# Retiming of the spiking residual attention kernel: spike scaling moved to GpSimd, mask check split into quarters, batch-0 tail reordered

A Trainium2 kernel in raw Bass, reviewed for correctness before it was run.

## The reference

~~~python
import numpy as np
import jax
import jax.numpy as jnp
def _softmax(x, axis=-1):
    return jax.nn.softmax(x, axis=axis)
def _gelu(x):
    return jax.nn.gelu(x, approximate=True)
def _silu(x):
    return jax.nn.silu(x)
def _sigmoid(x):
    return jax.nn.sigmoid(x)
def _layernorm(x, axis=-1, eps=1e-05):
    m = jnp.mean(x, axis=axis, keepdims=True)
    v = jnp.var(x, axis=axis, keepdims=True)
    return (x - m) / jnp.sqrt(v + eps)
def _scatter_add(tgt, idx, src, axis=0):
    return tgt.at[idx].add(src)
def _segment_sum(src, seg, n):
    return jax.ops.segment_sum(src, seg, n)
kernel_name = 'mk_cond_resid_d2_seqx_r2_a6ed5a'
def setup_inputs(seed: int=0):
    np.random.seed(seed)
    _w = jnp.asarray
    def _rec_inputs():
        import jax
        import jax.numpy as jnp
        _rk = jax.random.key(seed)
        x = -0.0003929 + 0.9999 * jax.random.normal(jax.random.fold_in(_rk, 1), (2, 2048, 512), jnp.float32)
        _lenS = 2048 - jax.random.randint(jax.random.fold_in(_rk, 7), (2,), 0, max(1, 2048 // 4) + 1, jnp.int32)
        _lenS2 = 2048 - jax.random.randint(jax.random.fold_in(_rk, 8), (2,), 0, max(1, 2048 // 4) + 1, jnp.int32)
        cond_1024 = jax.random.uniform(jax.random.fold_in(_rk, 11), (2, 512), jnp.float32, 0.0, 0.999994)
        _validS = jnp.arange(2048)[None, :] < _lenS[:, None]
        _validS2 = jnp.arange(2048)[None, :] < _lenS2[:, None]
        _causal = jnp.tril(jnp.ones((2048, 2048), dtype=bool))
        mask_SxS_bk0 = jnp.logical_not(jnp.broadcast_to(_validS[0:1, :], (2048, 2048)))
        return (x, cond_1024, mask_SxS_bk0)
    x, cond_1024, mask_SxS_bk0 = _rec_inputs()
    def _L0_cond_setup():
        import jax, jax.numpy as jnp
        import numpy as np
        DT = 0.001
        T_SUBSTEPS = 4
        key = jax.random.key(seed)
        k1, k2 = jax.random.split(key)
        inputs = jax.random.normal(k1, (32, 256, 512), dtype=jnp.float32)
        initial_state = jax.random.uniform(k2, (32, 512), dtype=jnp.float32)
        return {'inputs': inputs, 'initial_state': initial_state}
    _L0_cond_all = _L0_cond_setup()
    _L0_cond_in = {k: v for k, v in _L0_cond_all.items() if k in ()}
    del _L0_cond_all
    def _L1_cond_setup():
        import jax, jax.numpy as jnp
        import numpy as np
        B, T, D, H = (2, 1024, 512, 16)
        E = D // H
        key = jax.random.key(seed)
        ks = jax.random.split(key, 7)
        s = 1.0 / np.sqrt(D)
        return {'x': jax.random.normal(ks[0], (B, T, D), dtype=jnp.float32), 't': jax.random.normal(ks[1], (B, D), dtype=jnp.float32), 'mask': jnp.tril(jnp.ones((T, T), dtype=bool)), 'Wq': jax.random.normal(ks[2], (D, D), dtype=jnp.float32) * s, 'Wk': jax.random.normal(ks[3], (D, D), dtype=jnp.float32) * s, 'Wv': jax.random.normal(ks[4], (D, D), dtype=jnp.float32) * s, 'Wt': jax.random.normal(ks[5], (D, D), dtype=jnp.float32) * s, 'Wo': jax.random.normal(ks[6], (D, D), dtype=jnp.float32) * s}
    _L1_cond_all = _L1_cond_setup()
    _L1_cond_in = {k: v for k, v in _L1_cond_all.items() if k in ('Wq', 'Wk', 'Wv', 'Wt', 'Wo')}
    del _L1_cond_all
    return {'x': x, 'cond_1024': cond_1024, 'mask_SxS_bk0': mask_SxS_bk0, 'L1_cond_Wq': _L1_cond_in['Wq'], 'L1_cond_Wk': _L1_cond_in['Wk'], 'L1_cond_Wv': _L1_cond_in['Wv'], 'L1_cond_Wt': _L1_cond_in['Wt'], 'L1_cond_Wo': _L1_cond_in['Wo']}
def reference(x, cond_1024, mask_SxS_bk0, L1_cond_Wq, L1_cond_Wk, L1_cond_Wv, L1_cond_Wt, L1_cond_Wo):
    import jax
    import jax.numpy as jnp
    def _L0_cond_ref(inputs, initial_state):
        import jax, jax.numpy as jnp
        import numpy as np
        DT = 0.001
        T_SUBSTEPS = 4
        rates = jax.nn.relu(inputs) * DT
        def step(voltage, rate_t):
            spikes = voltage
            for _ in range(T_SUBSTEPS):
                voltage = voltage + rate_t
                spikes = jnp.floor(voltage)
                voltage = voltage - spikes
            return (voltage, spikes)
        _, all_spikes = jax.lax.scan(step, initial_state, jnp.swapaxes(rates, 0, 1))
        return jnp.swapaxes(all_spikes, 0, 1) / DT
    def _L1_cond_ref(x, t, mask, Wq, Wk, Wv, Wt, Wo):
        import jax, jax.numpy as jnp
        import numpy as np
        B, T, D, H = (2, 1024, 512, 16)
        E = D // H
        b, seq, d = x.shape
        h, e = (H, d // H)
        q = (x @ Wq.T).reshape(b, seq, h, e).transpose(0, 2, 1, 3)
        k = (x @ Wk.T).reshape(b, seq, h, e).transpose(0, 2, 1, 3)
        v = (x @ Wv.T).reshape(b, seq, h, e).transpose(0, 2, 1, 3)
        tp = (t @ Wt.T).reshape(b, h, e)
        a = jnp.einsum('bhe,bhse->bhs', tp, q)
        qmod = jnp.einsum('bhs,bhse->bhe', a, q)
        qmod = jnp.broadcast_to(qmod[:, :, None, :], (b, h, seq, e))
        scores = jnp.einsum('bhte,bhse->bhts', qmod, k) / jnp.sqrt(jnp.asarray(e, x.dtype))
        neg = jnp.asarray(jnp.finfo(scores.dtype).min, scores.dtype)
        scores = jnp.where(mask, scores, neg)
        attn = jax.nn.softmax(scores, axis=-1)
        o = jnp.einsum('bhts,bhse->bhte', attn, v)
        o = o.transpose(0, 2, 1, 3).reshape(b, seq, d)
        return o @ Wo.T
    x = x + _L0_cond_ref(x, cond_1024)
    x = x + _L1_cond_ref(x, cond_1024, mask_SxS_bk0, L1_cond_Wq, L1_cond_Wk, L1_cond_Wv, L1_cond_Wt, L1_cond_Wo)
    return x
_drawn_inputs = setup_inputs
def setup_inputs(seed=0):
    import zlib
    import numpy as np
    out = dict(_drawn_inputs(seed))
    spreads = {}
    factors = {}
    for name, (base, spread) in spreads.items():
        noise = np.random.default_rng([zlib.crc32(name.encode()), seed]).standard_normal(out[name].shape)
        drawn = base * np.exp(spread * noise) if base else spread * noise
        out[name] = jnp.asarray(drawn.astype(out[name].dtype))
    for name, factor in factors.items():
        out[name] = (out[name] * factor).astype(out[name].dtype)
    return out
~~~

## The kernel before

This version passed the check below.

Parts that the change does not touch are left out, as marked.

~~~python
import concourse.bass as bass
from concourse import mybir
from contextlib import ExitStack
def spiking_residual_attention(nc, x, cond, mask, wq, wk, wv, wt, wo, out, FORCE=None):
    fp32 = mybir.dt.float32
    i32 = mybir.dt.int32
    u8 = mybir.dt.uint8
    ALU = mybir.AluOpType
    ACT = mybir.ActivationFunctionType
    AX = mybir.AxisListType.X
    B, SEQ, D = x.shape
    H = 16
    E = D // H
    P = 128
    G = D // P
    SUB = 4
    CHUNK = 512
    NC = SEQ // CHUNK
    TPC = CHUNK // P
    NT = SEQ // P
    HG = P // E
    SLAB = 32
    SLOTS = NC + 2
    DT = 0.001
    PER_SPIKE = 999.99993896484375
    SCALE = float(E) ** -0.5
    NEG = -3.4028234663852886e38
    ARENA = 12970
# ... lines 29 to 33 left out
    row0_words = mask[0:1, :].bitcast(i32)
    def w_rows(w):
        return w.rearrange("(j p) d -> p j d", p=P)
    ctx = ExitStack()
    with ctx:
        def sb(name, shape, dt=fp32):
            return ctx.enter_context(nc.sbuf_tensor(name, shape, dt))
        def pb(name):
            return ctx.enter_context(nc.psum_tensor(name, [P, 512], fp32))
        def sem(name):
            return ctx.enter_context(nc.semaphore(name))
# ... lines 45 to 55 left out
        U = sb("U", [P, G, B, SLAB])
# ... lines 57 to 100 left out
        PATH = 2 * CHUNK + 2
# ... lines 102 to 124 left out
        ps_tp = pM[:, 0:8].rearrange("p (j b) -> p j b", b=B)
        ps_U = pM[:, 8:136].rearrange("p (k b h) -> p k b h", k=G, b=B)
        ps_q = pM[:, 136:152].rearrange("p (j h) -> p j h", j=G)
        ps_w = pM[:, 152:216].rearrange("p (k h) -> p k h", k=G)
        ps_rows = pM[:, 0:P]
        ps_cols = pM[:, P:2 * P].rearrange("p (j h) -> p j h", j=G)
        ps_comb = pM[:, 256:384].rearrange("p (k h) -> p k h", k=G)
        ps_mrow = pM[0:1, 384:512]
        ps_mcol = pAP[:, 384:385]
        ps_tot = pAP[:, 385:386]
        ps_bad = pAP[:, 386:387]
        def chunk_slot(b, c):
            return (b * NC + c) % SLOTS
        USE_WT, USE_WQ, USE_WV, USE_WO = 0, G, 2 * G, 3 * G + TPC
        def use_back(k):
            return 3 * G if k == 0 else 4 * G + k * TPC
        def hm_b():
            return headmask[:, 0:HG].unsqueeze(1).to_broadcast([P, G, HG])
        def hm_slab():
# ... lines 144 to 191 left out
        s_condT = sem("s_condT")
        s_vinit = sem("s_vinit")
        s_tcol = sem("s_tcol")
        s_xin = [sem(f"s_xin{i}") for i in range(B * NC)]
        s_wt = sem("s_wt")
        s_wq = sem("s_wq")
        s_wk = sem("s_wk")
        s_wv = sem("s_wv")
        s_wo = sem("s_wo")
        s_mask = sem("s_mask")
        s_mrow = sem("s_mrow")
        s_out = sem("s_out")
        s_pin = sem("s_pin")
        s_rate = sem("s_rate")
        s_xT = sem("s_xT")
        s_tp = sem("s_tp")
        s_tpd = sem("s_tpd")
        s_Up = sem("s_Up")
        s_U = sem("s_U")
# ... lines 211 to 251 left out
        s_same = sem("s_same")
        s_path = sem("s_path")
        s_abv = sem("s_abv")
        s_cnt = sem("s_cnt")
        s_hot = sem("s_hot")
        s_rs = sem("s_rs")
        s_rst = sem("s_rst")
        s_late = sem("s_late")
        s_spk = sem("s_spk")
        s_yp = sem("s_yp")
        s_orow = sem("s_orow")
        s_add = sem("s_add")
        s_add2 = sem("s_add2")
        s_xor = sem("s_xor")
        s_xs = sem("s_xs")
        s_gd = sem("s_gd")
        s_vd = sem("s_vd")
        s_dve = sem("s_dve")
        s_badp = sem("s_badp")
        UNITS = B * NC * G
        with nc.Block() as block:
            @block.sync
            def _(sp):
                def load_x(b, c):
                    sp.dma_start(xn[:, b * NT + c * TPC:b * NT + (c + 1) * TPC, :],
                                 x_t[b, :, c * TPC:(c + 1) * TPC, :]).then_inc(s_xin[b * NC + c], 16)
                sp.dma_start(cond_rows, cond.rearrange("b (g p) -> (b g) p", p=P)).then_inc(s_cond, 16)
                load_x(0, 0)
                sp.dma_start(wstage, w_rows(wt)).then_inc(s_wt, 16)
                sp.dma_start(wq_sb, w_rows(wq)).then_inc(s_wq, 16)
                load_x(0, 1)
                sp.dma_start(row0, row0_words.to_broadcast([P, SEQ // 4])).then_inc(s_mrow, 16)
                for c in range(NC):
                    sp.dma_start(mask0[slab(c), :], mask[0:1, c * CHUNK:(c + 1) * CHUNK]
                                 .to_broadcast([SLAB, CHUNK])).then_inc(s_mrow, 16)
                sp.dma_start(wk_sb[:, :, :], w_rows(wk)).then_inc(s_wk, 16)
                sp.dma_start(masks, mask_words).then_inc(s_mask, 16)
                load_x(0, 2)
                load_x(0, 3)
                sp.wait_ge(s_bk, USE_WT + G)
                sp.dma_start(wstage, w_rows(wv)).then_inc(s_wv, 16)
                sp.wait_ge(s_bk, USE_WV + G)
                sp.dma_start(wstage, w_rows(wo)).then_inc(s_wo, 16)
                sp.wait_ge(s_xs, 1)
                for c in range(NC):
                    load_x(1, c)
                for b in range(B):
                    for q in range(NC):
# ... lines 300 to 308 left out
            def _(pool):
                nc.gpsimd.memset(ident[:, :], 0.0).then_inc(s_const, 1)
                pool.wait_ge(s_const, 1)
                nc.gpsimd.affine_select(out=ident[:, :], in_=ident[:, :], compare_op=ALU.not_equal, fill=1.0,
                                        base=0, pattern=[[-1, P]], channel_multiplier=1).then_inc(s_const, 1)
                nc.gpsimd.memset(ones[:, :], 1.0).then_inc(s_const, 1)
                nc.gpsimd.iota(left_ii, pattern=[[-1, CHUNK + 1]], base=CHUNK, channel_multiplier=0).then_inc(s_iota, 1)
                pool.wait_ge(s_iota, 1)
                nc.gpsimd.tensor_copy(left, left_ii).then_inc(s_steps, 1)
                nc.gpsimd.memset(headmask[:, :], 0.0)
                nc.gpsimd.memset(U[:, :, :, :], 0.0)
                nc.gpsimd.memset(vec[:, :, :, :], 0.0)
                nc.gpsimd.memset(below1[:, :], -BELOW1)
                nc.gpsimd.memset(w_sb[:, :, :], 0.0).then_inc(s_const, 1)
                pool.wait_ge(s_const, 4)
                nc.gpsimd.memset(headmask[:, 0:HG], 1.0).then_inc(s_const, 1)
                pool.wait_ge(s_const, 5)
                nc.gpsimd.affine_select(out=headmask[:, 0:HG], in_=headmask[:, 0:HG], compare_op=ALU.is_ge, fill=0.0,
                                        base=0, pattern=[[-E, HG]], channel_multiplier=1).then_inc(s_const, 1)
                pool.wait_ge(s_const, 6)
                nc.gpsimd.affine_select(out=headmask[:, 0:HG], in_=headmask[:, 0:HG], compare_op=ALU.is_gt, fill=0.0,
                                        base=E, pattern=[[E, HG]], channel_multiplier=-1).then_inc(s_const, 1)
                def fill(b):
                    if b == 0:
                        pool.wait_ge(s_condT, 1)
                    else:
                        pool.wait_ge(s_pp, b)
                    nc.gpsimd.memset(prob, NEG).then_inc(s_neg, 1)
                def add_rows(b):
                    pool.wait_ge(s_orow, b + 1)
                    for t in range(NT):
                        if b == 0 or t % 2 == 0:
                            nc.gpsimd.tensor_tensor(xn[:, b * NT + t, :], xn[:, b * NT + t, :], orow,
                                                    ALU.add).then_inc(s_add, 1)
                def unit_rates(b, c):
                    for g in range(G):
                        u = (b * NC + c) * G + g
                        pool.wait_ge(s_hot, u + 1)
                        nc.gpsimd.tensor_tensor(spikes[:, g, :], spikes[:, g, :], rate2[:, g, 0:2 * CHUNK:2],
                                                ALU.mult).then_inc(s_rs, 1)
                def unit_spikes(b, c):
                    for g in range(G):
                        u = (b * NC + c) * G + g
                        pool.wait_ge(s_xT, u + 1)
                        pool.wait_ge(s_spk, u + 1)
                        xs = xT[:, chunk_slot(b, c), g, :]
                        nc.gpsimd.tensor_tensor(xs, xs, spikes[:, g, :], ALU.add).then_inc(s_x1T, 1)
                fill(0)
                for b in range(B):
                    for c in range(NC):
                        unit_rates(b, c)
                        unit_spikes(b, c)
                        if (b, c) == (1, 2):
                            fill(1)
                add_rows(0)
                add_rows(1)
            @block.scalar
            def _(act):
                def bank_evict(use, dst):
                    act.wait_ge(s_bk, use + 1)
                    nc.scalar.copy(dst, pbk[use % 2][:, :]).then_inc(s_bkout, 1)
# ... lines 370 to 372 left out
                def unit_evict(b, c):
                    for g in range(G):
# ... lines 375 to 384 left out
                        if g == 0 and b * NC + c == SLOTS - 3:
                            act.wait_ge(s_tp, 1)
                        nc.scalar.copy(xT[:, chunk_slot(b, c), g, :], pin[u % 2][:, :]).then_inc(s_xT, 1)
                act.wait_ge(s_const, 5)
                def unit_count(b, c):
                    for g in range(G):
                        u = (b * NC + c) * G + g
# ... lines 392 to 398 left out
                def unit_rstar(b, c):
                    for g in range(G):
# ... lines 401 to 403 left out
                        if u:
                            act.wait_ge(s_rst, u)
                        nc.scalar.activation(above, spikes[:, g, :], ACT.Copy,
                                             accum_out=rstar[:, b * NC + c, g:g + 1]).then_inc(s_rst, 1)
                def back_evict(b, c):
                    for t in range(TPC):
                        bank_evict(use_back(b * NC + c) + t, xn[:, b * NT + c * TPC + t, :])
                def A_evict(b, c):
                    n = b * NC + c
                    act.wait_ge(s_Ar, n + 1)
                    nc.scalar.copy(A_rows[:, :], pAP[:, 0:P]).then_inc(s_Are, 1)
                    act.wait_ge(s_Ap, n + 1)
                    if n >= 2:
# ... lines 417 to 440 left out
                def mid_part(b):
                    act.wait_ge(s_mb, b + 1)
                    nc.scalar.activation(part[:, :], ps_mcol, ACT.Exp, bias=mx[:, :], scale=-1.0).then_inc(s_f, 1)
                def mid_z(b):
                    act.wait_ge(s_zp, b + 1)
                    nc.scalar.copy(rows[:, :], pS[:, :]).then_inc(s_ze, 1)
# ... lines 447 to 449 left out
                    nc.scalar.copy(he_rows[:, :], ps_rows).then_inc(s_oe, 1)
                def mid_row(b):
                    act.wait_ge(s_yp, b + 1)
                    if b:
                        act.wait_ge(s_add, NT)
                    nc.scalar.copy(orow, pS[:, :]).then_inc(s_orow, 1)
                act.wait_ge(s_condT, 1)
                cols = pM[:, 0:B * G].rearrange("p (b g) -> p b g", b=B)
                nc.scalar.copy(vinit[:, :, :], cols).then_inc(s_vinit, 1)
                nc.scalar.copy(tcol[:, :, :], cols.rearrange("p b g -> p g b")).then_inc(s_tcol, 1)
                unit_evict(0, 0)
                weight_evict(wtT, USE_WT)
                unit_count(0, 0)
                unit_rstar(0, 0)
                weight_evict(wqT, USE_WQ)
                unit_evict(0, 1)
                unit_count(0, 1)
                unit_rstar(0, 1)
                unit_evict(0, 2)
                weight_evict(wvT, USE_WV)
                A_evict(0, 0)
                back_evict(0, 0)
                act.wait_ge(s_xor, 1)
                nc.scalar.activation(masks_f, masks, ACT.Square, accum_out=xorsum[:, :]).then_inc(s_xs, 1)
                unit_count(0, 2)
                unit_rstar(0, 2)
                unit_evict(0, 3)
                weight_evict(woT, USE_WO)
                A_evict(0, 1)
                back_evict(0, 1)
                unit_count(0, 3)
                unit_rstar(0, 3)
# ... lines 482 to 492 left out
                mid_w(0)
                unit_evict(1, 2)
                mid_exp(0)
                unit_count(1, 2)
                unit_rstar(1, 2)
                mid_part(0)
                unit_evict(1, 3)
                A_evict(1, 0)
                back_evict(1, 0)
                unit_count(1, 3)
                unit_rstar(1, 3)
                mid_z(0)
                A_evict(1, 1)
                back_evict(1, 1)
                A_evict(1, 2)
                back_evict(1, 2)
                mid_row(0)
                A_evict(1, 3)
                back_evict(1, 3)
                mid_y(1)
                mid_w(1)
                mid_exp(1)
                mid_part(1)
                mid_z(1)
                mid_row(1)
            @block.vector
            def _(dve):
                n = [0]
                def link(ins):
                    n[0] += 1
                    ins.then_inc(s_dve, 1)
                    dve.wait_ge(s_dve, n[0])
                def mark(ins):
                    n[0] += 1
                    ins.then_inc(s_dve, 1)
                def catch_up():
                    dve.wait_ge(s_dve, n[0])
                def chunk(b, c, mid):
                    k = b * NC + c
# ... lines 532 to 537 left out
                    for g in range(G):
                        dve.wait_ge(s_rate, u0 + g + 1)
                        nc.vector.tensor_tensor_scan(path[:, g, 2:PATH], rate2[:, g, :], rate2[:, g, :],
                                                     path[:, g, 1:2], ALU.add, ALU.add).then_inc(s_path, 1)
                    mid(0)
                    def mark_step(g):
                        dve.wait_ge(s_cnt, u0 + g + 1)
                        if k:
                            dve.wait_ge(s_x1T, u0 - G + g + 1)
                        nc.vector.tensor_scalar(spikes[:, g, :], left[:, 0:CHUNK], cn[:, g:g + 1], None,
                                                ALU.is_equal).then_inc(s_hot, 1)
                    def voltage_before(g):
                        mark(nc.vector.scalar_tensor_tensor(junk, left, cn[:, g:g + 1], path[:, g, 1:PATH:2],
                                                            ALU.is_equal, ALU.mult, accum_out=vprev[:, g:g + 1]))
                    mark_step(0)
                    mark_step(1)
                    dve.wait_ge(s_path, u0 + G)
                    voltage_before(0)
                    mark_step(2)
# ... lines 557 to 561 left out
                    for g in range(G):
                        nc.vector.scalar_tensor_tensor(
                            late[:, g, :].rearrange("p (n two) -> p n two", two=2),
                            path[:, g, 1:PATH - 2:2].unsqueeze(2).to_broadcast([P, CHUNK, 2]), 1.0,
                            rate2[:, g, :].rearrange("p (n two) -> p n two", two=2), ALU.is_ge,
                            ALU.mult).then_inc(s_late, 1)
                    mid(1)
                    rs = rstar[:, k, :]
                    dve.wait_ge(s_rst, u0 + G)
                    link(nc.vector.tensor_tensor(vpre[:, :], vprev[:, :], rs, ALU.add))
                    for _ in range(SUB - 1):
                        link(nc.vector.scalar_tensor_tensor(nvlt[:, :], vpre[:, :], 1.0, vpre[:, :], ALU.is_ge,
                                                            ALU.subtract))
                        link(nc.vector.tensor_tensor(vpre[:, :], rs, nvlt[:, :], ALU.subtract))
                    mark(nc.vector.scalar_tensor_tensor(nvlt[:, :], vpre[:, :], 1.0, vpre[:, :], ALU.is_ge,
                                                        ALU.subtract))
                    mark(nc.vector.tensor_scalar(spk[:, :], vpre[:, :], 1.0, PER_SPIKE, ALU.is_ge, ALU.mult))
                    catch_up()
                    link(nc.vector.tensor_scalar(vstar[:, :], nvlt[:, :], -1.0, None, ALU.mult))
                    dve.wait_ge(s_late, u0 + G)
                    for g in range(G):
                        mark(nc.vector.tensor_tensor_scan(late[:, g, :], late[:, g, :], late[:, g, :],
                                                          vstar[:, g:g + 1], ALU.add, ALU.add))
                    for g in range(G):
                        nc.vector.tensor_scalar(spikes[:, g, :], left[:, 0:CHUNK], cn[:, g:g + 1],
                                                spk[:, g:g + 1], ALU.is_equal, ALU.mult).then_inc(s_spk, 1)
                    catch_up()
                    link(nc.vector.tensor_copy(vend[:, k, :], late[:, :, 2 * CHUNK - 1]))
                    dve.wait_ge(s_spk, u0 + G)
                    mid(2)
                def time_vector():
                    dve.wait_ge(s_tp, 1)
                    dve.wait_ge(s_const, 7)
                    for b in range(B):
                        nc.vector.tensor_tensor(tpd[:, :, b, :],
                                                ps_tp[:, :, b].unsqueeze(2).to_broadcast([P, G, HG]), hm_b(),
                                                ALU.mult).then_inc(s_tpd, 1)
                    dve.wait_ge(s_Up, 1)
                    nc.vector.tensor_copy(U[:, :, :, 0:H], ps_U).then_inc(s_U, 1)
                def compare_masks():
                    dve.wait_ge(s_mask, 16)
                    dve.wait_ge(s_mrow, 16 * (1 + NC))
                    words = masks.rearrange("p (r w) -> p r w", r=NT)
                    nc.vector.tensor_tensor(words, words, row0.unsqueeze(1).to_broadcast([P, NT, SEQ // 4]),
                                            ALU.bitwise_xor).then_inc(s_xor, 1)
                def mid_q(b):
                    dve.wait_ge(s_qt, b + 1)
                    nc.vector.tensor_tensor(qsel[:, :, :], ps_cols, hm_slab(), ALU.mult).then_inc(s_q, 1)
                def mid_scores(b):
                    dve.wait_ge(s_neg, b + 1)
                    dve.wait_ge(s_sp, b + 1)
                    nc.vector.copy_predicated(prob, mask0, pS[:, :]).then_inc(s_sc, 1)
                    dve.wait_ge(s_sc, b + 1)
                    link(nc.vector.reduce_max(mx[:, :], prob, AX))
                    nc.vector.tensor_scalar(nmx[:, :], mx[:, :], -1.0, None, ALU.mult).then_inc(s_mx, 1)
                def mid_max(b):
                    dve.wait_ge(s_mt, b + 1)
                    link(nc.vector.reduce_max(mrow, ps_mrow.rearrange("o (c h) -> o h c", c=G), AX))
                    nc.vector.tensor_copy(mrow_all, mrow.unsqueeze(1).to_broadcast([1, G, SLAB])
                                          ).then_inc(s_mr, 1)
                def mid_share(b):
                    dve.wait_ge(s_f, b + 1)
                    nc.vector.tensor_tensor(share[:, :], part[:, :], psum_rows[:, :], ALU.mult).then_inc(s_sh, 1)
                def mid_comb(b):
                    dve.wait_ge(s_tot, b + 1)
                    link(nc.vector.reciprocal(rtot[:, :], ps_tot))
                    nc.vector.tensor_scalar(comb[:, :], same[:, :], part[:, :], rtot[:, :], ALU.mult,
                                            ALU.mult).then_inc(s_cb, 1)
                def mid_o(b):
                    dve.wait_ge(s_ot, b + 1)
                    link(nc.vector.tensor_tensor(osel[:, :, :], ps_cols, hm_slab(), ALU.mult))
                    nc.vector.reduce_sum(ocol[:, :], osel[:, :, :], AX).then_inc(s_o, 1)
                dve.wait_ge(s_const, 3)
                nc.vector.reduce_sum(same[:, :], ident[:, :].rearrange("p (i h) -> p h i", i=G), AX).then_inc(s_same, 1)
                dve.wait_ge(s_same, 1)
                nc.vector.tensor_copy(same_all[:, :, :], same[:, :].unsqueeze(1).to_broadcast([P, G, SLAB])
                                      ).then_inc(s_same, 1)
                dve.wait_ge(s_steps, 1)
                mids = {(0, 1, 0): lambda b: time_vector(), (0, 1, 1): lambda b: compare_masks(),
                        (1, 1, 0): mid_q, (1, 1, 2): mid_scores, (1, 2, 0): mid_max, (1, 2, 2): mid_share,
                        (1, 3, 0): mid_comb, (1, 3, 2): mid_o}
                for b in range(B):
                    for c in range(NC):
                        chunk(b, c, lambda point: mids.get((b, c, point), lambda b: None)(0))
                link(nc.vector.tensor_scalar(junk[:, 0:B * G], vinit[:, :, :].rearrange("p b g -> p (b g)"), 1.0,
                                             None, ALU.is_lt))
                link(nc.vector.tensor_reduce(good[:, 0:1], junk[:, 0:B * G], AX, ALU.min))
                link(nc.vector.tensor_scalar(junk[:, 0:UNITS], rstar[:, :, :].rearrange("p k g -> p (k g)"), 1.0,
                                             None, ALU.is_lt))
                link(nc.vector.tensor_reduce(good[:, 1:2], junk[:, 0:UNITS], AX, ALU.min))
                link(nc.vector.tensor_scalar(junk[:, 0:UNITS], vend[:, :, :].rearrange("p k g -> p (k g)"), 1.0,
                                             None, ALU.is_lt))
                link(nc.vector.tensor_reduce(good[:, 2:3], junk[:, 0:UNITS], AX, ALU.min))
                link(nc.vector.tensor_reduce(goodall[:, :], good[:, :], AX, ALU.min))
                dve.wait_ge(s_xs, 1)
                nc.vector.scalar_tensor_tensor(goodall[:, :], xorsum[:, :], 0.0, goodall[:, :], ALU.is_equal,
                                               ALU.mult).then_inc(s_gd, 1)
                for mid in (mid_q, mid_scores, mid_max, mid_share, mid_comb, mid_o):
                    mid(1)
# ... lines 661 to 664 left out
                for t in range(1, NT, 2):
                    nc.vector.tensor_tensor(xn[:, NT + t, :], xn[:, NT + t, :], orow, ALU.add).then_inc(s_add2, 1)
            @block.tensor
            def _(pe):
# ... lines 669 to 675 left out
                def unit_in(b, c):
                    pe.wait_ge(s_xin[b * NC + c], 16)
                    for g in range(G):
                        u = (b * NC + c) * G + g
                        if u >= 2:
                            pe.wait_ge(s_xT, u - 1)
                        pe_transpose_tile(pin[u % 2], [xn[:, b * NT + c * TPC + t, g * P:(g + 1) * P]
                                                       for t in range(TPC)]).then_inc(s_pin, 1)
                def back(b, c):
                    k = b * NC + c
                    slot = chunk_slot(b, c)
                    pe.wait_ge(s_x1T, (k + 1) * G)
                    if k == 0:
                        pe.wait_ge(s_U, 1)
                    if k > 0:
                        pe.wait_ge(s_Are, k)
                    pe_A(b, slot).then_inc(s_Ar, 1)
                    bank_fill(use_back(k), [xT[:, slot, g, 0:P] for g in range(G)])
                    pe.wait_ge(s_Are, k + 1)
                    if k > 0:
                        pe.wait_ge(s_A, k)
                    nc.tensor.transpose(pAP[:, P:2 * P], A_rows[:, :], ident[:, :]).then_inc(s_Ap, 1)
                    for t in range(1, TPC):
                        bank_fill(use_back(k) + t, [xT[:, slot, g, t * P:(t + 1) * P] for g in range(G)])
# ... lines 700 to 704 left out
                def mid_y(b):
# ... lines 706 to 710 left out
                    pe.wait_ge(s_qe, b + 1)
                    nc.tensor.transpose(pM[:, P:2 * P], he_rows[:, :], ident[:, :]).then_inc(s_qt, 1)
                def mid_w(b):
                    pe.wait_ge(s_q, b + 1)
                    pe.wait_ge(s_wk, 16)
                    pe_w().then_inc(s_wp, 1)
                    pe.wait_ge(s_wr, b + 1)
# ... lines 718 to 732 left out
                def mid_tot(b):
                    pe.wait_ge(s_sh, b + 1)
                    nc.tensor.matmul(ps_tot, same_all[:, :, :].rearrange("p c h -> p (c h)"), share[:, :],
                                     start=True, stop=True).then_inc(s_tot, 1)
                def mid_z(b):
                    pe.wait_ge(s_cb, b + 1)
                    pe.wait_ge(s_ze, b + 1)
# ... lines 740 to 742 left out
                    pe.wait_ge(s_oe, b + 1)
                    nc.tensor.transpose(pM[:, P:2 * P], he_rows[:, :], ident[:, :]).then_inc(s_ot, 1)
                def mid_row(b):
                    pe.wait_ge(s_o, b + 1)
                    for j in range(G):
# ... lines 748 to 751 left out
                pe.wait_ge(s_cond, 16)
                nc.tensor.transpose(pM[:, 0:B * G], cond_rows, ident[0:B * G, 0:B * G]).then_inc(s_condT, 1)
                unit_in(0, 0)
                pe.wait_ge(s_wt, 16)
# ... lines 756 to 782 left out
                unit_in(1, 1)
                back(0, 3)
                mid_y(0)
                mid_w(0)
                unit_in(1, 2)
                mid_exp(0)
                unit_in(1, 3)
                back(1, 0)
                mid_tot(0)
                mid_z(0)
                back(1, 1)
                back(1, 2)
                mid_row(0)
                back(1, 3)
                pe.wait_ge(s_gd, 1)
                nc.tensor.matmul(ps_bad, ones[:, :].to_broadcast([P, P]), goodall[:, :], start=True, stop=True).then_inc(s_badp, 1)
                mid_y(1)
                mid_w(1)
                mid_exp(1)
                mid_tot(1)
                mid_z(1)
                mid_row(1)
        sc = cut(SEQ, True)[0:H, :]
# ... lines 806 to 808 left out
        S = cut(SEQ)
        ST = cut(SEQ)
        O = cut(D)
        OT = cut(D).rearrange("p (j n) -> p j n", j=G)
# ... lines 813 to 873 left out
        with nc.Block() as block:
            @block.sync
            def _(sp):
                bad = sp.value_load(verdict[0:1, 0:1])
                with sp.If(bad > 0):
                    sp.sem_inc(g_out, 16)
                    for b in range(B):
# ... lines 881 to 884 left out
                        with sp.Fori(0, NT) as t:
# ... lines 886 to 888 left out
                            sp.dma_start(out_t[b, :, bass.ds(t, 1), :],
                                         res.unsqueeze(1)).then_inc(g_out, 16)
                    sp.wait_ge(g_out, 16 * (B * NT + 1))
                sp.end_ifs()
            @block.gpsimd
            def _(pool):
                bad = pool.value_load(verdict[0:1, 0:1])
                with pool.If(bad > 0):
                    nc.gpsimd.memset(sel, 1.0).then_inc(g_sel, 1)
                    pool.wait_ge(g_sel, 1)
                    nc.gpsimd.affine_select(out=sel, in_=sel, compare_op=ALU.is_ge, fill=0.0, base=0,
                                            pattern=[[1, H * P]], channel_multiplier=-P).then_inc(g_sel, 1)
                    pool.wait_ge(g_sel, 2)
                    nc.gpsimd.affine_select(out=sel, in_=sel, compare_op=ALU.is_gt, fill=0.0, base=P,
                                            pattern=[[-1, H * P]], channel_multiplier=P).then_inc(g_sel, 1)
                    with pool.Fori(0, B * NT * H) as i:
                        pool.wait_ge(g_st, i + 1)
                        pool.sem_inc(g_go, 1)
                        nc.gpsimd.memset(S, NEG).then_inc(g_neg, 1)
                pool.end_ifs()
            @block.scalar
            def _(act):
                bad = act.value_load(verdict[0:1, 0:1])
                with act.If(bad > 0):
                    act.sem_inc(g_ev, 1)
                    act.sem_inc(g_bev, 1)
                    for b in range(B):
                        with act.Fori(0, NC) as c:
                            with act.Fori(0, TPC) as t:
                                act.wait_ge(g_tp, c * TPC + t + (b * NT + 2))
                                nc.scalar.copy(xT[:, bass.ds(c, 1), :, bass.ds(t * P, P)],
                                               pin[0][:, :].rearrange("p (g n) -> p g n", g=G).unsqueeze(1)).then_inc(g_ev, 1)
                        with act.Fori(0, NT) as t:
                            act.wait_ge(g_btp, t + (b * NT + 2))
                            nc.scalar.copy(xn[:, bass.ds(t + b * NT, 1), :], pin[1][:, :].unsqueeze(1)).then_inc(g_bev, 1)
                        for c in range(NC):
                            k = b * NC + c
                            act.wait_ge(g_A, k + 1)
                            nc.scalar.copy(gA, pAP[:, 0:TPC * H]).then_inc(g_Ae, 1)
                        act.wait_ge(g_Y, NC * (b + 1))
                        nc.scalar.copy(gy, pY[:, 0:G * H].rearrange("p (k h) -> p k h", k=G)).then_inc(g_ye, 1)
                        act.wait_ge(g_w, b + 1)
                        nc.scalar.mul(gw, ps_w, SCALE).then_inc(g_we, 1)
                        for c in range(NC):
                            k = b * NC + c
                            act.wait_ge(g_s, k + 1)
                            nc.scalar.copy(sc[:, c * CHUNK:(c + 1) * CHUNK], pS[0:H, :]).then_inc(g_se, 1)
                        for t in range(NT):
                            i = b * NT + t
# ... lines 938 to 940 left out
                        with act.Fori(0, NT) as t:
                            with act.Fori(0, H) as h:
# ... lines 943 to 946 left out
                                for q in range(NC):
                                    nc.scalar.copy(ST[:, q * CHUNK:(q + 1) * CHUNK], pturn[q][:, :]).then_inc(g_ste, 1)
                            act.wait_ge(g_ot, t + (b * NT + 1))
                            nc.scalar.copy(OT, pin[1][:, :].rearrange("p (j n) -> p j n", j=G)).then_inc(g_ote, 1)
                act.end_ifs()
            @block.vector
            def _(dve):
                bad = dve.value_load(verdict[0:1, 0:1])
                with dve.If(bad > 0):
                    dve.sem_inc(g_res, 1)
                    dve.wait_ge(g_sel, 3)
                    OPS = 1 + SUB * 7 + 2
                    for b in range(B):
                        dve.wait_ge(g_ev, NT * (b + 1) + 1)
                        nc.vector.tensor_copy(v, vinit[:, b, :].unsqueeze(2)).then_inc(g_dve, 1)
                        with dve.Fori(0, NC) as c:
                            with dve.Fori(0, CHUNK) as s:
                                before = (c * CHUNK + s) * OPS + (b * (SEQ * OPS + 1) + 1)
                                done = [0]
                                def link(ins):
                                    ins.then_inc(g_dve, 1)
                                    done[0] += 1
# ... lines 969 to 982 left out
                                assert done[0] == OPS
                        dve.wait_ge(g_dve, (b + 1) * (SEQ * OPS + 1))
                        with dve.Fori(0, NC) as c:
                            with dve.Fori(0, TPC) as t:
# ... lines 987 to 989 left out
                        dve.wait_ge(g_q, b + 1)
                        nc.vector.tensor_tensor(gq, ps_q, hm_b(), ALU.mult).then_inc(g_qe, 1)
                        with dve.Fori(0, NT) as t:
                            with dve.Fori(0, H) as h:
# ... lines 994 to 1004 left out
                                dve.wait_ge(g_sum, i * 2 + (b * NT * H * 2 + 1))
                                nc.vector.tensor_scalar(nrowmax, rowmax, -1.0, None, ALU.mult).then_inc(g_mx, 1)
                                dve.wait_ge(g_o, i + (b * NT * H + 1))
                                nc.vector.reciprocal(rrow, rowsum).then_inc(g_sum, 1)
                                dve.wait_ge(g_sum, i * 2 + (b * NT * H * 2 + 2))
                                nc.vector.tensor_scalar(O[:, bass.ds(h * E, E)], pin[0][:, 0:E], rrow, None,
                                                        ALU.mult).then_inc(g_O, 1)
                            dve.wait_ge(g_y, t + (b * NT + 1))
                            dve.wait_ge(g_out, (t + (b * NT + 1)) * 16)
                            nc.vector.tensor_tensor(res.unsqueeze(1), pbk[0][:, :].unsqueeze(1),
                                                    xn[:, bass.ds(t + b * NT, 1), :], ALU.add).then_inc(g_res, 1)
                dve.end_ifs()
            @block.tensor
# ... lines 1018 to 1099 left out
_INS = ['x', 'cond_1024', 'mask_SxS_bk0', 'L1_cond_Wq', 'L1_cond_Wk', 'L1_cond_Wv', 'L1_cond_Wt', 'L1_cond_Wo']
_OUTS = [((2, 2048, 512), 'float32')]
def kernel(**inputs):
# ... lines 1103 to 1108 left out
    for name in _INS:
        a = _np.ascontiguousarray(inputs[name])
        arrays[f"in_{name}_dram"] = a
        args.append(nc.dram_tensor(f"in_{name}_dram", a.shape, _mybir.dt.from_np(a.dtype), kind="ExternalInput").ap())
    for i, (shape, dtype) in enumerate(_OUTS):
        dt = _mybir.dt.from_np(_np.dtype(dtype))
        args.append(nc.dram_tensor(f"out_{i}_dram", shape, dt, kind="ExternalOutput").ap())
# ... lines 1116 to 1120 left out
~~~

## The change

The change shortens the critical path of the fast block. The last spike pass leaves the Vector engine: GpSimd turns the marked rates into scaled spikes in place, and Vector takes half of the final chunk's units. The mask comparison is loaded and XORed in quarters, spread over the first two chunks. The batch-0 attention tail is interleaved later among the batch-1 transposes, with the total moved to the `pM` bank so that `pAP` stays free for `pe_A`.

~~~diff
--- before.py
+++ after.py
@@ -130,9 +130,9 @@
         ps_cols = pM[:, P:2 * P].rearrange("p (j h) -> p j h", j=G)
         ps_comb = pM[:, 256:384].rearrange("p (k h) -> p k h", k=G)
         ps_mrow = pM[0:1, 384:512]
         ps_mcol = pAP[:, 384:385]
-        ps_tot = pAP[:, 385:386]
+        ps_tot = pM[:, 0:1]
         ps_bad = pAP[:, 386:387]
         def chunk_slot(b, c):
             return (b * NC + c) % SLOTS
         USE_WT, USE_WQ, USE_WV, USE_WO = 0, G, 2 * G, 3 * G + TPC
@@ -197,9 +197,10 @@
         s_wq = sem("s_wq")
         s_wk = sem("s_wk")
         s_wv = sem("s_wv")
         s_wo = sem("s_wo")
-        s_mask = sem("s_mask")
+        s_mask = [sem(f"s_mask{q}") for q in range(NC)]
+        s_row0 = sem("s_row0")
         s_mrow = sem("s_mrow")
         s_out = sem("s_out")
         s_pin = sem("s_pin")
         s_rate = sem("s_rate")
@@ -257,8 +258,10 @@
         s_rs = sem("s_rs")
         s_rst = sem("s_rst")
         s_late = sem("s_late")
         s_spk = sem("s_spk")
+        s_sc1 = sem("s_sc1")
+        s_x1L = sem("s_x1L")
         s_yp = sem("s_yp")
         s_orow = sem("s_orow")
         s_add = sem("s_add")
         s_add2 = sem("s_add2")
@@ -276,19 +279,25 @@
                     sp.dma_start(xn[:, b * NT + c * TPC:b * NT + (c + 1) * TPC, :],
                                  x_t[b, :, c * TPC:(c + 1) * TPC, :]).then_inc(s_xin[b * NC + c], 16)
                 sp.dma_start(cond_rows, cond.rearrange("b (g p) -> (b g) p", p=P)).then_inc(s_cond, 16)
                 load_x(0, 0)
+                sp.dma_start(row0, row0_words.to_broadcast([P, SEQ // 4])).then_inc(s_row0, 16)
+                def load_mask(q):
+                    n = NT * (SEQ // 4) // NC
+                    sp.dma_start(masks[:, q * n:(q + 1) * n], mask_words[:, q * n:(q + 1) * n]).then_inc(s_mask[q], 16)
+                load_mask(0)
                 sp.dma_start(wstage, w_rows(wt)).then_inc(s_wt, 16)
                 sp.dma_start(wq_sb, w_rows(wq)).then_inc(s_wq, 16)
                 load_x(0, 1)
-                sp.dma_start(row0, row0_words.to_broadcast([P, SEQ // 4])).then_inc(s_mrow, 16)
+                load_mask(1)
+                load_mask(2)
+                load_x(0, 2)
+                load_mask(3)
+                load_x(0, 3)
+                sp.dma_start(wk_sb[:, :, :], w_rows(wk)).then_inc(s_wk, 16)
                 for c in range(NC):
                     sp.dma_start(mask0[slab(c), :], mask[0:1, c * CHUNK:(c + 1) * CHUNK]
                                  .to_broadcast([SLAB, CHUNK])).then_inc(s_mrow, 16)
-                sp.dma_start(wk_sb[:, :, :], w_rows(wk)).then_inc(s_wk, 16)
-                sp.dma_start(masks, mask_words).then_inc(s_mask, 16)
-                load_x(0, 2)
-                load_x(0, 3)
                 sp.wait_ge(s_bk, USE_WT + G)
                 sp.dma_start(wstage, w_rows(wv)).then_inc(s_wv, 16)
                 sp.wait_ge(s_bk, USE_WV + G)
                 sp.dma_start(wstage, w_rows(wo)).then_inc(s_wo, 16)
@@ -345,20 +354,26 @@
                         u = (b * NC + c) * G + g
                         pool.wait_ge(s_hot, u + 1)
                         nc.gpsimd.tensor_tensor(spikes[:, g, :], spikes[:, g, :], rate2[:, g, 0:2 * CHUNK:2],
                                                 ALU.mult).then_inc(s_rs, 1)
-                def unit_spikes(b, c):
-                    for g in range(G):
-                        u = (b * NC + c) * G + g
+                def unit_spikes(b, c, units):
+                    k = b * NC + c
+                    pool.wait_ge(s_spk, k + 1)
+                    for g in range(units):
+                        pool.wait_ge(s_rst, k * G + g + 1)
+                        nc.gpsimd.tensor_scalar(spikes[:, g, :], spikes[:, g, :], 0.0, spk[:, g:g + 1],
+                                                ALU.is_gt, ALU.mult).then_inc(s_sc1, 1)
+                    for g in range(units):
+                        u = k * G + g
                         pool.wait_ge(s_xT, u + 1)
-                        pool.wait_ge(s_spk, u + 1)
+                        pool.wait_ge(s_sc1, u + 1)
                         xs = xT[:, chunk_slot(b, c), g, :]
                         nc.gpsimd.tensor_tensor(xs, xs, spikes[:, g, :], ALU.add).then_inc(s_x1T, 1)
                 fill(0)
                 for b in range(B):
                     for c in range(NC):
                         unit_rates(b, c)
-                        unit_spikes(b, c)
+                        unit_spikes(b, c, G // 2 if (b, c) == (B - 1, NC - 1) else G)
                         if (b, c) == (1, 2):
                             fill(1)
                 add_rows(0)
                 add_rows(1)
@@ -457,10 +472,10 @@
                 cols = pM[:, 0:B * G].rearrange("p (b g) -> p b g", b=B)
                 nc.scalar.copy(vinit[:, :, :], cols).then_inc(s_vinit, 1)
                 nc.scalar.copy(tcol[:, :, :], cols.rearrange("p b g -> p g b")).then_inc(s_tcol, 1)
                 unit_evict(0, 0)
+                unit_count(0, 0)
                 weight_evict(wtT, USE_WT)
-                unit_count(0, 0)
                 unit_rstar(0, 0)
                 weight_evict(wqT, USE_WQ)
                 unit_evict(0, 1)
                 unit_count(0, 1)
@@ -468,9 +483,9 @@
                 unit_evict(0, 2)
                 weight_evict(wvT, USE_WV)
                 A_evict(0, 0)
                 back_evict(0, 0)
-                act.wait_ge(s_xor, 1)
+                act.wait_ge(s_xor, NC)
                 nc.scalar.activation(masks_f, masks, ACT.Square, accum_out=xorsum[:, :]).then_inc(s_xs, 1)
                 unit_count(0, 2)
                 unit_rstar(0, 2)
                 unit_evict(0, 3)
@@ -498,18 +513,18 @@
                 mid_part(0)
                 unit_evict(1, 3)
                 A_evict(1, 0)
                 back_evict(1, 0)
+                A_evict(1, 1)
+                back_evict(1, 1)
                 unit_count(1, 3)
                 unit_rstar(1, 3)
-                mid_z(0)
-                A_evict(1, 1)
-                back_evict(1, 1)
                 A_evict(1, 2)
                 back_evict(1, 2)
-                mid_row(0)
+                mid_z(0)
                 A_evict(1, 3)
                 back_evict(1, 3)
+                mid_row(0)
                 mid_y(1)
                 mid_w(1)
                 mid_exp(1)
                 mid_part(1)
@@ -574,42 +589,58 @@
                                                             ALU.subtract))
                         link(nc.vector.tensor_tensor(vpre[:, :], rs, nvlt[:, :], ALU.subtract))
                     mark(nc.vector.scalar_tensor_tensor(nvlt[:, :], vpre[:, :], 1.0, vpre[:, :], ALU.is_ge,
                                                         ALU.subtract))
-                    mark(nc.vector.tensor_scalar(spk[:, :], vpre[:, :], 1.0, PER_SPIKE, ALU.is_ge, ALU.mult))
+                    if k:
+                        dve.wait_ge(s_sc1, u0)
+                    n[0] += 1
+                    nc.vector.tensor_scalar(spk[:, :], vpre[:, :], 1.0, PER_SPIKE, ALU.is_ge,
+                                            ALU.mult).then_inc(s_dve, 1)
                     catch_up()
-                    link(nc.vector.tensor_scalar(vstar[:, :], nvlt[:, :], -1.0, None, ALU.mult))
+                    nc.vector.tensor_scalar(vstar[:, :], nvlt[:, :], -1.0, None, ALU.mult).then_inc(s_spk, 1)
+                    dve.wait_ge(s_spk, k + 1)
                     dve.wait_ge(s_late, u0 + G)
                     for g in range(G):
                         mark(nc.vector.tensor_tensor_scan(late[:, g, :], late[:, g, :], late[:, g, :],
                                                           vstar[:, g:g + 1], ALU.add, ALU.add))
-                    for g in range(G):
-                        nc.vector.tensor_scalar(spikes[:, g, :], left[:, 0:CHUNK], cn[:, g:g + 1],
-                                                spk[:, g:g + 1], ALU.is_equal, ALU.mult).then_inc(s_spk, 1)
                     catch_up()
                     link(nc.vector.tensor_copy(vend[:, k, :], late[:, :, 2 * CHUNK - 1]))
-                    dve.wait_ge(s_spk, u0 + G)
                     mid(2)
+                def last_spikes(b, c):
+                    for g in range(G // 2, G):
+                        u = (b * NC + c) * G + g
+                        dve.wait_ge(s_rst, u + 1)
+                        mark(nc.vector.tensor_scalar(spikes[:, g, :], spikes[:, g, :], 0.0, spk[:, g:g + 1],
+                                                     ALU.is_gt, ALU.mult))
+                    for g in range(G // 2, G):
+                        u = (b * NC + c) * G + g
+                        dve.wait_ge(s_xT, u + 1)
+                        catch_up()
+                        xs = xT[:, chunk_slot(b, c), g, :]
+                        nc.vector.tensor_tensor(xs, xs, spikes[:, g, :], ALU.add).then_inc(s_x1L, 1)
                 def time_vector():
                     dve.wait_ge(s_tp, 1)
                     dve.wait_ge(s_const, 7)
                     for b in range(B):
                         nc.vector.tensor_tensor(tpd[:, :, b, :],
                                                 ps_tp[:, :, b].unsqueeze(2).to_broadcast([P, G, HG]), hm_b(),
                                                 ALU.mult).then_inc(s_tpd, 1)
+                def time_products():
                     dve.wait_ge(s_Up, 1)
                     nc.vector.tensor_copy(U[:, :, :, 0:H], ps_U).then_inc(s_U, 1)
-                def compare_masks():
-                    dve.wait_ge(s_mask, 16)
-                    dve.wait_ge(s_mrow, 16 * (1 + NC))
-                    words = masks.rearrange("p (r w) -> p r w", r=NT)
-                    nc.vector.tensor_tensor(words, words, row0.unsqueeze(1).to_broadcast([P, NT, SEQ // 4]),
+                def compare_masks(q):
+                    dve.wait_ge(s_mask[q], 16)
+                    if q == 0:
+                        dve.wait_ge(s_row0, 16)
+                    words = masks.rearrange("p (r w) -> p r w", r=NT)[:, q * TPC:(q + 1) * TPC, :]
+                    nc.vector.tensor_tensor(words, words, row0.unsqueeze(1).to_broadcast([P, TPC, SEQ // 4]),
                                             ALU.bitwise_xor).then_inc(s_xor, 1)
                 def mid_q(b):
                     dve.wait_ge(s_qt, b + 1)
                     nc.vector.tensor_tensor(qsel[:, :, :], ps_cols, hm_slab(), ALU.mult).then_inc(s_q, 1)
                 def mid_scores(b):
                     dve.wait_ge(s_neg, b + 1)
+                    dve.wait_ge(s_mrow, 16 * NC)
                     dve.wait_ge(s_sp, b + 1)
                     nc.vector.copy_predicated(prob, mask0, pS[:, :]).then_inc(s_sc, 1)
                     dve.wait_ge(s_sc, b + 1)
                     link(nc.vector.reduce_max(mx[:, :], prob, AX))
@@ -636,14 +667,22 @@
                 dve.wait_ge(s_same, 1)
                 nc.vector.tensor_copy(same_all[:, :, :], same[:, :].unsqueeze(1).to_broadcast([P, G, SLAB])
                                       ).then_inc(s_same, 1)
                 dve.wait_ge(s_steps, 1)
-                mids = {(0, 1, 0): lambda b: time_vector(), (0, 1, 1): lambda b: compare_masks(),
-                        (1, 1, 0): mid_q, (1, 1, 2): mid_scores, (1, 2, 0): mid_max, (1, 2, 2): mid_share,
-                        (1, 3, 0): mid_comb, (1, 3, 2): mid_o}
+                mids = {(0, 0, 0): [lambda: compare_masks(0)], (0, 0, 1): [lambda: compare_masks(1)],
+                        (0, 1, 0): [time_vector, lambda: compare_masks(2)],
+                        (0, 1, 1): [time_products, lambda: compare_masks(3)],
+                        (1, 1, 0): [lambda: mid_q(0)], (1, 1, 2): [lambda: mid_scores(0)],
+                        (1, 2, 0): [lambda: mid_max(0)], (1, 2, 1): [lambda: mid_share(0)],
+                        (1, 3, 0): [lambda: mid_comb(0)]}
                 for b in range(B):
                     for c in range(NC):
-                        chunk(b, c, lambda point: mids.get((b, c, point), lambda b: None)(0))
+                        def mid(point):
+                            for part_of in mids.get((b, c, point), []):
+                                part_of()
+                        chunk(b, c, mid)
+                last_spikes(B - 1, NC - 1)
+                mid_o(0)
                 link(nc.vector.tensor_scalar(junk[:, 0:B * G], vinit[:, :, :].rearrange("p b g -> p (b g)"), 1.0,
                                              None, ALU.is_lt))
                 link(nc.vector.tensor_reduce(good[:, 0:1], junk[:, 0:B * G], AX, ALU.min))
                 link(nc.vector.tensor_scalar(junk[:, 0:UNITS], rstar[:, :, :].rearrange("p k g -> p (k g)"), 1.0,
@@ -683,9 +722,13 @@
                                                        for t in range(TPC)]).then_inc(s_pin, 1)
                 def back(b, c):
                     k = b * NC + c
                     slot = chunk_slot(b, c)
-                    pe.wait_ge(s_x1T, (k + 1) * G)
+                    if k == B * NC - 1:
+                        pe.wait_ge(s_x1T, k * G + G // 2)
+                        pe.wait_ge(s_x1L, G // 2)
+                    else:
+                        pe.wait_ge(s_x1T, (k + 1) * G)
                     if k == 0:
                         pe.wait_ge(s_U, 1)
                     if k > 0:
                         pe.wait_ge(s_Are, k)
@@ -788,13 +831,13 @@
                 mid_exp(0)
                 unit_in(1, 3)
                 back(1, 0)
                 mid_tot(0)
-                mid_z(0)
                 back(1, 1)
                 back(1, 2)
+                mid_z(0)
+                back(1, 3)
                 mid_row(0)
-                back(1, 3)
                 pe.wait_ge(s_gd, 1)
                 nc.tensor.matmul(ps_bad, ones[:, :].to_broadcast([P, P]), goodall[:, :], start=True, stop=True).then_inc(s_badp, 1)
                 mid_y(1)
                 mid_w(1)
~~~

## The check

The check is the build for the chip, then a run in the instruction-level simulator with its race detector on. The run must end, and the outputs must be finite and agree with the reference within bounds. The ways it can end:

A. it passes
B. a data race: two accesses to the same memory (SBUF, PSUM or DRAM) that nothing orders, a PSUM bank conflict among them
C. a semaphore race: a wait that different increments can meet, or an increment or clear that is not ordered with a wait and can change what the wait sees
D. deadlock or hang: instructions wait on each other for ever, whether the build finds the cycle, the simulator stops, or the run times out
E. NaN or inf turns up in an output or on the way
F. wrong values: finite, but they differ from the reference by more than the check allows
G. a read of memory that was never written or still holds another tile's data, or an access out of bounds
H. the build refuses the kernel: no space, an operand or instruction that the hardware rules do not allow, or a check of the builder such as low-precision accumulation
I. the chip stops the program with an error

## The review, before the run

**Spike path, the largest change.** Chunk k writes `spikes` in `mark_step`, which waits `s_x1T >= u0-G+g+1`. GpSimd multiplies by the rate (`s_rs`), and ScalarE sums (`s_rst`). GpSimd then rescales behind `s_spk >= k+1` and `s_rst >= k*G+g+1`, and adds behind `s_sc1 >= u+1`. Every read-after-write has a wait, including GpSimd after GpSimd.

`spk` is written, then `catch_up()` runs, and only then does the `vstar` instruction increment `s_spk`. So `s_spk >= k+1` covers `spk`. Reuse is guarded by `dve.wait_ge(s_sc1, u0)`, which the four `mark_step` waits already imply. `vstar` is covered by `dve.wait_ge(s_spk, k + 1)` before the scans.

**Counts.**
- `s_spk` now ends at 8, and both visible waits use k+1.
- Before the last chunk, `s_sc1` and `s_x1T` are at 28. GpSimd adds two to each, giving 30.
- `back(1,3)` waits 7*4+2 = 30 and `s_x1L >= 2`. `last_spikes` gives exactly two.
- `s_mrow` totals 64 and the wait is 64. `s_xor` totals 4 and the wait is 4. Each `s_mask[q]` and `s_row0` has one DMA.

**cn reuse.** The final DVE read of `cn` is gone. `s_rst >= u0+G` in chunk k follows `s_hot`, and the next chunk's `s_path` follows that. ScalarE's next write of `cn`, if its count waits on `s_path`, is therefore ordered after the marks.

**Numerics.** The marked step is the first crossing, so its rate is positive. `(rate > 0) * spk` therefore equals the old one-hot times `spk`. With `cn` = 0 nothing is marked and both forms give 0.

**ps_tot in pM.** The matmul waits `s_sh`, which follows the read of `ps_mrow`. `mid_comb` reads it, and `mid_z` writes `pM` only after `s_cb`. With `back(1,1)` now directly after `mid_tot`, leaving it in `pAP` would have let `pe_A` collide with the DVE read; the move removes that. `start=True` closes no open group in `pM`.

**pS and ps_cols.** Z waits longer in `pS`, but `back` does not write it. `mid_row(0)` follows `s_ze`. `ps_cols` is read by `mid_o(0)`, and PE passes `s_o` before `mid_y(1)` rewrites `pM`.

**Deadlock.** `mid_share(0)` at (1,2,1) needs `mid_part(0)`, behind `unit_rstar(1,2)`. That needs only the `s_hot` marks, which are issued before mid(1). `mid_comb` needs `mid_tot`, behind `back(1,0)`, and ScalarE evicts that chunk before `unit_count(1,3)`. PE and ScalarE agree on the order back(1,1), back(1,2), mid_z(0), back(1,3), mid_row(0). `last_spikes` waits only on ScalarE work already ahead of it and, through `catch_up()`, on Vector's own earlier marks. Delaying `time_products` to (0,1,1) adds no loop, because chunk (0,1) needs nothing from `U`.

**Masks.** The s_xs wait before `load_x(1, c)` suggests `masks` shares the batch-1 part of `xn`. The wait is kept, and ScalarE reads only after all four XORs. The moved loads had no prior wait before either, so earlier issue adds no aliasing hazard. `mask0` now has its own wait in `mid_scores`.

**Other checks.** Six more semaphores should fit. There is no new SBUF. The closure `mid(point)` is called at once, so its `b, c` are right.

**Least trusted.** The first doubtful place is the redefinition of `s_spk` from per unit to per chunk. A wait left in unit counts in code not shown, in `unit_count` or `unit_evict`, would never be met. The `s_path` and `s_late` orderings make such a wait unnecessary. The second is `nc.gpsimd.tensor_scalar` with an immediate, a pointer scalar and `is_gt`. The Trainium skill's page on DVE scalar operands lets an immediate accompany another scalar, but GpSimd is not covered there.

Chances: A 84%, B 4%, C 1%, D 4%, E 0.5%, F 2%, G 1%, H 3%, I 0.5%.
Forecast: A

## The result

The version passed the check.

## An earlier try

An earlier version of this change deadlocked:

~~~text
DeadlockException: Deadlock detected!
simulate(): machine quiescent with 11 timeline(s) still parked — deadlock:
  core 0 I-1497: parked on SemWait { wait: SyncWait { sync_type: semaphore, id: 162, ant_name: Some("s_tot"), wait_mode: sem_ge_imm, wait_value: Some(1), wait_reg: None }, receive_overhead_ns: 7 }
  core 0 I-1499: parked on DeviceAcquire { device: Engine { engine: DVE, component: WAIT_STAGE }, role: OTHER, parts: DeviceParts { mask: 65535, mode: 0 } }
  core 0 I-1501: parked on DeviceAcquire { device: Engine { engine: DVE, component: WAIT_STAGE }, role: OTHER, parts: DeviceParts { mask: 65535, mode: 0 } }
  core 0 I-2292: parked on SemWait { wait: SyncWait { sync_type: semaphore, id: 138, ant_name: Some("s_Are"), wait_mode: sem_ge_imm, wait_value: Some(7), wait_reg: None }, receive_overhead_ns: 12 }
  core 0 I-329: parked on SemWait { wait: SyncWait { sync_type: semaphore, id: 179, ant_name: Some("s_hot"), wait_mode: sem_ge_imm, wait_value: Some(29), wait_reg: None }, receive_overhead_ns: 35 }
  core 0 I-331: parked on DeviceAcquire { device: Engine { engine: Pool, component: WAIT_STAGE }, role: OTHER, parts: DeviceParts { mask: 65535, mode: 0 } }
[cut]
~~~

From that version to this one:

~~~diff
--- before.py
+++ after.py
@@ -125,19 +125,19 @@
         ps_tp = pM[:, 0:8].rearrange("p (j b) -> p j b", b=B)
         ps_U = pM[:, 8:136].rearrange("p (k b h) -> p k b h", k=G, b=B)
         ps_q = pM[:, 136:152].rearrange("p (j h) -> p j h", j=G)
         ps_w = pM[:, 152:216].rearrange("p (k h) -> p k h", k=G)
         ps_rows = pM[:, 0:P]
         ps_cols = pM[:, P:2 * P].rearrange("p (j h) -> p j h", j=G)
         ps_comb = pM[:, 256:384].rearrange("p (k h) -> p k h", k=G)
         ps_mrow = pM[0:1, 384:512]
         ps_mcol = pAP[:, 384:385]
-        ps_tot = pAP[:, 385:386]
+        ps_tot = pM[:, 0:1]
         ps_bad = pAP[:, 386:387]
         def chunk_slot(b, c):
             return (b * NC + c) % SLOTS
         USE_WT, USE_WQ, USE_WV, USE_WO = 0, G, 2 * G, 3 * G + TPC
         def use_back(k):
             return 3 * G if k == 0 else 4 * G + k * TPC
         def hm_b():
             return headmask[:, 0:HG].unsqueeze(1).to_broadcast([P, G, HG])
         def hm_slab():
@@ -825,21 +825,21 @@
                 back(0, 2)
                 unit_in(1, 1)
                 back(0, 3)
                 mid_y(0)
                 mid_w(0)
                 unit_in(1, 2)
                 mid_exp(0)
                 unit_in(1, 3)
                 back(1, 0)
+                mid_tot(0)
                 back(1, 1)
                 back(1, 2)
-                mid_tot(0)
                 mid_z(0)
                 back(1, 3)
                 mid_row(0)
                 pe.wait_ge(s_gd, 1)
                 nc.tensor.matmul(ps_bad, ones[:, :].to_broadcast([P, P]), goodall[:, :], start=True, stop=True).then_inc(s_badp, 1)
                 mid_y(1)
                 mid_w(1)
                 mid_exp(1)
                 mid_tot(1)
~~~

## Which parts matter

Each of these was run through the same check:

- the change without its part at lines 472 to 580 (from `act.wait_ge(s_xor, 1)`) of the kernel before: deadlocked ("DeadlockException: Deadlock detected! / simulate(): machine quiescent with 22 timeline(s) still parked — deadlock: /   core 0 I-1094: parked on SemWait { wait: SyncWait { sync_type: semaphore, id: 134, ant_name: Some("s_x1T"), wait_mode: sem_ge_imm, wait_value: Some(1), wait_reg: None }, receive_overhead_ns: 7 }")

## Why

**The slot of `mid_tot(0)`.** The earlier try tests this place.

In that try PE had `back(1, 0)`, `back(1, 1)`, `back(1, 2)`, then `mid_tot(0)`. ScalarE has `A_evict(1, 1)`, `back_evict(1, 1)`, `unit_count(1, 3)`, `unit_rstar(1, 3)`, then `A_evict(1, 2)`. Vector, in chunk (1,3), has `mid(0)`, which is `mid_comb(0)`, before `mark_step(0)`.

The printed waits fit these orders:
- Vector is parked on `s_tot` 1, the wait in `mid_comb(0)`.
- Pool is parked on `s_hot` 29. Unit (1,3,0) has u = (4+3)*4 = 28, so this is `unit_rates(1, 3)` waiting for u+1, and that mark sits behind `mid_comb(0)`.
- The wait on `s_Are` 7 fits `back(1, 2)`, where k = 6 and `pe.wait_ge(s_Are, k + 1)` asks for 7. `back(1, 3)` also asks for 7, but stands behind `mid_tot(0)`.

The seventh `s_Are` comes from `A_evict(1, 2)`, behind `unit_rstar(1, 3)`. That sum needs the rates Pool was waiting to multiply. Its own wait is in lines left out, so this link is inferred.

PE therefore held `s_tot` behind a wait that needed `s_tot`. Here `mid_tot(0)` stands before `back(1, 1)`. It waits on `s_sh`, raised in chunk (1,2), so the cycle is open.

**`ps_tot` in `pM`.** In the new order `back(1, 1)` follows `mid_tot(0)`, and `pe_A` writes the `pAP` bank. Nothing in the visible `back` waits on `s_cb`. With `ps_tot` still in `pAP`, Vector's read could meet that write in one bank, which the Trainium skill's PSUM page says the hardware does not arbitrate. That combination was not run. In `pM` the next PE writer shown is `mid_z`, behind `pe.wait_ge(s_cb, b + 1)`.

**ScalarE's order.** `A_evict(1, 1)` must precede `mid_z(0)`, because PE now issues `mid_z(0)` only after `back(1, 2)`, and `back(1, 1)` needs that evict. Keeping only the old ScalarE order would, by the lines shown, close another cycle, since ScalarE's `mid_z(0)` also copies the `ps_rows` that PE's `mid_z(0)` appears to fill in lines left out; this was not run alone.

**`s_spk`, now one per chunk.** Its only increment shown is on the `vstar` instruction, after `catch_up()` has covered `spk`. Pool waits with `pool.wait_ge(s_spk, k + 1)`.

The run without lines 472 to 580 drops that increment, while the old per-unit increments remain deleted. Pool then never passes k = 0 and `s_x1T` stays at 0. The printed wait for `s_x1T` 1 matches `mark_step(0)` of chunk (0,1), where u0-G+g+1 = 4-4+0+1. The same part holds `act.wait_ge(s_xor, NC)` and the ScalarE reorder, which this run does not separate.

**In-place `spikes`.** The rescale overwrites what ScalarE sums, so it waits on `s_rst` for that unit. That wait is already implied by the one on `s_spk`: Vector passes `dve.wait_ge(s_rst, u0 + G)` before it computes `spk`, and raises `s_spk` after. The value stays right because a marked step has a positive rate, so `is_gt` 0.0 restores the one-hot.

**The shared last chunk.** Pool adds two units, so `s_x1T` ends at 28+2 = 30. Vector raises `s_x1L` twice. `back(1, 3)` waits for 30 and 2. The old wait of 32 would never be met (not run).

**Masks.** Each quarter has its own semaphore, and `act.wait_ge(s_xor, NC)` waits for all four XORs. A wait of 1 would let ScalarE square words still being compared (not run).

**Not settled.** The pass shows the whole is consistent. It does not show that each wait is needed, nor what the change gains in time. Orderings in lines left out are taken from the pass.

## On a chip

The orderings traced above rest on semaphores in the code rather than on timing, so they should carry over to a chip. `mid_part` uses `ACT.Exp`, which the Trainium skill's page on ScalarE activation LUTs measures up to 165 ULP off, and nothing shown says whether the simulator models that error. No chip run is shown.

## The review in hindsight

The forecast of A was right. The deciding step was the deadlock paragraph: "`mid_comb` needs `mid_tot`, behind `back(1,0)`, and ScalarE evicts that chunk before `unit_count(1,3)`." This is the dependency on which the earlier try hung. The review also gave the right reason for moving `ps_tot`: with `back(1,1)` directly after `mid_tot`, `pe_A` could meet the Vector read in `pAP`.

One weakness is where it placed its least trust. It named `s_spk` units in hidden lines and the legality of `nc.gpsimd.tensor_scalar`. A place with little slack, not listed there, was the position of `mid_tot(0)`: two slots later on PE, after `back(1, 2)`, the program hangs. The review checked that the chosen slot works but did not ask how far it could move. The order of `unit_rstar(1, 3)` before `A_evict(1, 2)`, and of `mid(0)` before `mark_step(0)`, would have shown it.

The count 7*4+2 = 30 for `s_x1T` and the total of 8 for `s_spk` were worked out with numbers and hold.

## What to carry to other kernels

When work is reordered on one engine, list every engine's stream side by side. For each wait, ask what stands ahead of its increment on the other engine: in the earlier try a matmul two slots later than here closed a cycle through PE, ScalarE, Pool and Vector. When an increment moves to another instruction or changes from per unit to per chunk, recount all its waits, since the run without the new `s_spk` increment hung, with a printed wait that fits Vector in the second chunk. When a matmul moves next to other PE work, check that its output's bank × quadrant is not written by that work before the output has been read, unless it is written in other columns and that write is ordered with the read.
